# A change to a kernel

A Trainium2 kernel in Tile. Each change is traced through the code before it is run; then its result is given, and at the end why.

## The inputs

The reference program's inputs, by name, type and shape:

~~~text
L0_attn_x: float32 [2, 2048, 256]
L0_attn_Wq: float32 [256, 256]
L0_attn_bq: float32 [256]
L0_attn_Wk: float32 [256, 256]
L0_attn_bk: float32 [256]
L0_attn_Wv: float32 [256, 256]
L0_attn_bv: float32 [256]
L0_attn_Wo: float32 [256, 256]
L0_attn_bo: float32 [256]
L0_attn_rel_bias: float32 [32, 16]
L0_attn_W1: float32 [256, 256]
L0_attn_b1: float32 [256]
L0_attn_W2: float32 [256, 256]
L0_attn_b2: float32 [256]
L0_ffn_q_node_w: float32 [15, 256]
L0_ffn_q_node_b: float32 [15]
L0_ffn_q_w1: float32 [16, 256, 64]
L0_ffn_q_b1: float32 [16, 64]
L0_ffn_q_w2: float32 [16, 64, 256]
L0_ffn_q_b2: float32 [16, 256]
L0_ffn_k_node_w: float32 [15, 256]
L0_ffn_k_node_b: float32 [15]
L0_ffn_k_w1: float32 [16, 256, 64]
L0_ffn_k_b1: float32 [16, 64]
L0_ffn_k_w2: float32 [16, 64, 256]
L0_ffn_k_b2: float32 [16, 256]
L0_ffn_v_node_w: float32 [15, 256]
L0_ffn_v_node_b: float32 [15]
L0_ffn_v_w1: float32 [16, 256, 64]
L0_ffn_v_b1: float32 [16, 64]
L0_ffn_v_w2: float32 [16, 64, 256]
L0_ffn_v_b2: float32 [16, 256]
~~~

## The kernel

This version passes the check below. Parts that the changes do not touch are left out, as marked.

~~~python
from contextlib import ExitStack, nullcontext
import numpy as np
import concourse.bass as bass
from concourse import mybir
F32 = mybir.dt.float32
F32R = mybir.dt.float32r
BF = mybir.dt.bfloat16
U32 = mybir.dt.uint32
AF = mybir.ActivationFunctionType
ALU = mybir.AluOpType
AX = mybir.AxisListType
DRAM = bass.MemoryType.DRAM
PSUM = bass.MemoryType.PSUM
P = 128
S = 2048
D = 256
NB = 16
# ... lines 18 to 33 stand in the diff
        self.tc, self.nc, self.I, self.out = tc, tc.nc, I, out
        pool = lambda n, b, **k: ctx.enter_context(tc.tile_pool(name=n, bufs=b, **k))
        self.const = pool("const", 1)
        self.sb = pool("sb", 2)
        self.ps = pool("ps", 2, space=PSUM)
        self.dr = pool("dr", 1, space=DRAM)
        self.st = [dict() for _ in range(2)]
        self.gates, self.wdma = [], None
        dd = lambda n, s, dt=F32: self.dr.tile(s, dt, name=n)
        self.X1 = [dd(f"x1{b}", [S, D]) for b in range(2)]
        self.X2 = [dd(f"x2{b}", [S, D]) for b in range(2)]
        self.H = [dd(f"hh{b}", [S, D]) for b in range(2)]
        self.QD = [dd(f"qd{b}", [2, D, S]) for b in range(2)]
        self.KD = [dd(f"kd{b}", [2, D, S]) for b in range(2)]
        self.VD = [dd(f"vd{b}", [S, NB * VA]) for b in range(2)]
        self.NBD = [dd(f"nbd{b}", [S, D]) for b in range(2)]
# ... lines 50 to 56 stand in the diff
        return self.ps.tile([P, 512], F32, name=name, tag="A", bufs=4)
    def psM(self, name="psM"):
        return self.ps.tile([P, 1024], F32, name=name, tag="M", bufs=2)
    def row(self, name, shape=(P, D)):
        return self.sb.tile(list(shape), F32, name=name, tag="row", bufs=10)
    def setup(self):
        nc, I, c = self.nc, self.I, self.const
        def load(name, shape, src, eng=None):
            t = c.tile(shape, F32, name=name)
            (eng or nc.sync).dma_start(t, src)
            return t
        self.ident = load("ident", [P, P], I["ident"])
        self.nwT = load("nwT", [P, 2, NF * NN], I["node_wT"].rearrange("(c p) n -> p c n", p=P))
        nb = load("nb", [P, NF * NN], I["node_b"].broadcast_to((P, NF * NN)))
        self.nnb = c.tile([P, NF * NN], F32, name="nnb")
        nc.vector.tensor_scalar(self.nnb, nb, -1.0, None, ALU.mult)
        self.iot = load("iot", [P, 64], I["iot"])
        tri32 = load("tri32", [P, P], I["tri"])
        self.tri = c.tile([P, P], BF, name="trib")
        nc.vector.tensor_copy(self.tri, tri32)
        self.onesb = c.tile([P, P], BF, name="onesb")
        nc.vector.memset(self.onesb, 1.0)
        warm = self.row("warm").bitcast(BF)
        nc.vector.memset(warm, 0.0)
# ... lines 81 to 89 stand in the diff
        for k in range(4):
            h = c.tile([P, P], F32, name=f"hid{k}")
            nc.vector.memset(h[64:P, :], 0.0)
            nc.vector.memset(h[64:65, :], 1.0)
            self.hid.append(h)
        self.hidn = 0
        self.wb = []
        for k in range(WB):
            w = c.tile([P, 2, WC], F32, name=f"wb{k}")
            nc.gpsimd.memset(w[64:P, :, W1C:], 0.0)
            self.wb.append(w)
        self.wn = 0
        self.XS = [self.dr.tile([SL, D], F32, name=f"xs{k}") for k in range(2)]
        self.YS = [[self.dr.tile([SL, D], F32, name=f"ys{b}{f}") for f in range(NF)] for b in range(2)]
        self.qka = [None] * 3
    def zero_slots(self, k):
        nc = self.nc
        if k == 0:
# ... lines 108 to 115 stand in the diff
        def load(name, shape, src):
            t = c.tile(shape, F32, name=name)
            nc.sync.dma_start(t, src)
            return t
        ch = "(c p) n -> p c n"
        self.WqT = load("WqT", [P, 2, D], I["WqT"].rearrange(ch, p=P))
        self.WkT = load("WkT", [P, 2, D], I["WkT"].rearrange(ch, p=P))
        self.WvT = load("WvT", [P, 2, D], I["WvT"].rearrange(ch, p=P))
        self.WoT = load("WoT", [P, 2, D], I["WoT"].rearrange(ch, p=P))
        self.bqk = load("bqk", [P, 2, 2], I["bqk"].rearrange("w (c p) -> p w c", p=P))
        self.bv = load("bv", [P, D], I["bv"].broadcast_to((P, D)))
        self.bo = load("bo", [P, D], I["bo"].broadcast_to((P, D)))
        self.b12 = load("b2", [P, D], I["b2"].broadcast_to((P, D)))
        self.rb = load("rb", [P, 2, 16], I["rb2"].broadcast_to((P, 2, 16)))
        self.far = load("far", [P, 2, P], I["farm"])
        ones = c.tile([P, 16], F32, name="ones")
        nc.vector.memset(ones, 1.0)
        zeros = c.tile([P, 16], F32, name="zeros")
        nc.vector.memset(zeros, 0.0)
        self.zrow = self.dr.tile([1, S], F32, name="zrow")
        nc.sync.dma_start(self.zrow.rearrange("o (p a) -> (o p) a", p=P), zeros)
        self.one = self.dr.tile([1, S], F32, name="oned")
        nc.sync.dma_start(self.one.rearrange("o (p a) -> (o p) a", p=P), ones)
        self.w12 = self.sb.tile([P, 4, D], F32, name="w12", tag="h4", bufs=1)
        w1, w2 = self.w12[:, 0:2], self.w12[:, 2:4]
        self.b1 = b1 = self.sb.tile([P, 2], F32, name="b1", tag="b1", bufs=1)
        nc.sync.dma_start(w1, I["W1"].rearrange(ch, p=P))
        nc.sync.dma_start(w2, I["W2T"].rearrange(ch, p=P))
        nc.sync.dma_start(b1, I["b1"].rearrange("o (c p) -> p (o c)", p=P))
        yield
        self.W12 = c.tile([P, 2, D], F32, name="W12")
        for m in range(2):
            ps = self.psT("psw", "bg")
            for k in range(2):
                nc.tensor.matmul(ps[:, :D], w1[:, k, m * P : (m + 1) * P], w2[:, k, :], start=k == 0, stop=k == 1)
            nc.vector.tensor_copy(self.W12[:, m, :], ps[:, :D])
            yield
        ps = self.psT("psw", "bg")
        for k in range(2):
            nc.tensor.matmul(ps[:, :D], b1[:, k : k + 1].broadcast_to((P, P)), w2[:, k, :], start=k == 0, stop=k == 1)
        nc.vector.tensor_tensor(self.b12, ps[:, :D], self.b12, ALU.add)
        yield
    def behind(self):
        return self.tc.issue_after(self.wdma.ins) if self.wdma else nullcontext()
# ... lines 160 to 162 left out
    def stats(self, x, mv):
        st = self.sb.tile([P, 6], F32, name="bnst", tag="bnst", bufs=3)
        self.nc.vector.bn_stats(st, x)
        self.nc.vector.bn_aggr(mv, st)
    def rstd(self, mv, n, eps):
        r = self.sb.tile([P, n], F32, name="rstd", tag=f"rstd{n}", bufs=5)
        v = self.sb.tile([P, n], F32, name="veps", tag=f"veps{n}", bufs=5)
        self.nc.vector.tensor_scalar(v, mv, eps, None, ALU.add)
        self.pool(self.nc.gpsimd.tensor_tensor(r, v, self.mhalf[:, :n], ALU.pow))
        return r
    def route_load(self, b, g, src):
        st = self.st[b]
        xt = self.k4("xn").rearrange("p (i d) -> p i d", i=4)
# ... lines 176 to 189 stand in the diff
            st["bits"] = self.sb.tile([P, NB, NF * NN], BF, name="bits", tag="bits", bufs=1)
        xt = st["xn"][g]
        mv = self.sb.tile([P, 4, 2], F32, name="mv", tag="mv4", bufs=5)
        for i in range(4):
            self.stats(xt[:, i], mv[:, i])
            if i < 3:
# ... lines 196 to 202 stand in the diff
            pt = self.psT("ptr", tag)
            for i in range(4):
                nc.tensor.transpose(pt[:, i * P : (i + 1) * P], xt[:, i, c * P : (c + 1) * P], self.ident)
            nc.scalar.copy(xT[:, c, :], pt)
        yield
        sc = self.psT("psc", "bg")
        for i in range(4):
            for c in range(2):
                nc.tensor.matmul(
                    sc[:, i * 64 : i * 64 + NF * NN], xT[:, c, i * P : (i + 1) * P], self.nwT[:, c, :],
                    start=c == 0, stop=c == 1,
                )
        nc.vector.tensor_tensor(
            st["bits"][:, 4 * g : 4 * g + 4, :],
            sc[:, :256].rearrange("p (i n) -> p i n", i=4)[:, :, : NF * NN],
            self.nnb[:, None, :].broadcast_to((P, 4, NF * NN)),
            ALU.is_ge,
        )
    def route_sort(self, b, f0=0, f1=NF):
        nc, v = self.nc, self.nc.vector
        st = self.st[b]
        n = f1 - f0
        G = NB * n
        bits = st["bits"].rearrange("p i (f n) -> p i f n", f=NF)[:, :, f0:f1]
        def shape(t, s):
            k = "abc"[: len(s) - 1]
            pat = "p (%s) -> p %s" % (" ".join(k), " ".join(k))
            return t[:, : int(np.prod(s[1:]))].rearrange(pat, **dict(zip(k, s[1:])))
        def T(name, s, dt=F32, bufs=1):
            m = int(np.prod(s[1:])) * NF // n
            return shape(self.sb.tile([P, m], dt, name=name, tag=name, bufs=bufs), s)
        def R(n, s):
            return shape(self.k4(n), s)
        cur = None
        for lev in range(4):
            w = 1 << lev
            nx = T(f"oh{lev}", [P, G, 2 * w], BF)
            n4 = nx.rearrange("p (i f) (w t) -> p i f w t", f=n, t=2)
            bl = bits[:, :, :, w - 1 : 2 * w - 1]
            if lev == 0:
                v.tensor_copy(n4[:, :, :, :, 1], bl)
                v.tensor_scalar(n4[:, :, :, :, 0], bl, -1.0, 1.0, ALU.mult, ALU.add)
            else:
                c4 = cur.rearrange("p (i f) w -> p i f w", f=n)
                v.tensor_tensor(n4[:, :, :, :, 1], c4, bl, ALU.mult)
# ... lines 248 to 251 left out
        W = n * NL
        e01 = self.k4("ex").bitcast(BF)
        e01 = [e01[:, 1024 * k : 1024 * k + NB * W] for k in range(2)]
        ex = e01[0]
        v.memset(ex[:, :W], 0.0)
        v.tensor_copy(ex[:, W:], oh[:, : (NB - 1) * W])
        for k in range(4):
            s = W << k
            e2 = e01[(k + 1) % 2]
            v.tensor_copy(e2[:, :s], ex[:, :s])
            v.tensor_tensor(e2[:, s:], ex[:, s:], ex[:, : NB * W - s], ALU.add)
            ex = e2
            yield
        rk = R("rk", [P, NB, W])
        for lo in (0, NB * W // 2):
            ps = self.psT("psr", "bg")
            hi = lo + NB * W // 2
            nc.tensor.matmul(ps[:, : NB * W // 2], self.tri, oh[:, lo:hi], start=True, stop=False)
            nc.tensor.matmul(ps[:, : NB * W // 2], self.onesb, ex[:, lo:hi], start=False, stop=True)
            nc.scalar.copy(rk.rearrange("p i w -> p (i w)")[:, lo:hi], ps[:, : NB * W // 2])
            yield
        psn = self.psT("psn", "bg")
        nc.tensor.matmul(psn[:, :W], self.onesb, ex[:, (NB - 1) * W :], start=True, stop=False)
        nc.tensor.matmul(psn[:, :W], self.onesb, oh[:, (NB - 1) * W :], start=False, stop=True)
        yield
        cnt = T("cnt", [P, W])
# ... lines 278 to 284 stand in the diff
        yield
        inc = T("inc0", [P, n, NL])
        v.tensor_copy(inc, oc)
        for k in range(4):
            s = 1 << k
            i2 = T(f"inc{(k + 1) % 2}", [P, n, NL])
            v.tensor_copy(i2[:, :, :s], inc[:, :, :s])
            v.tensor_tensor(i2[:, :, s:], inc[:, :, s:], inc[:, :, : NL - s], ALU.add)
            inc = i2
        yield
# ... lines 295 to 307 stand in the diff
        v.tensor_tensor(t1.rearrange("p i w -> p (i w)"), t1.rearrange("p i w -> p (i w)"), oh, ALU.mult)
        yield
        sl = T("sl", [P, G])
        v.tensor_reduce(sl, t1.rearrange("p i (f l) -> p (i f) l", f=n), AX.X, ALU.add)
        pos = T("pos", [P, NB, n], U32, 4)
        v.tensor_copy(pos.rearrange("p i f -> p (i f)"), sl)
        for f in range(f0, f1):
            st["pos", f] = pos[:, :, f - f0 : f - f0 + 1]
# ... lines 316 to 335 stand in the diff
        tc, st = self.tc, self.st[b]
        ws = st.setdefault(("ws", f, st["ph", f]), [])
        with ExitStack() as after:
            for g in self.gates + [m.ins for m in ws[:1]]:
                after.enter_context(tc.issue_after(g))
            m = self.nc.gpsimd.indirect_dma_start(
                out=self.xs(b, f), out_offset=bass.IndirectOffsetOnAxis(ap=st["pos", f][:, i], axis=0),
                in_=st["xn"][i // 4][:, i % 4], in_offset=None,
            )
        key = f"xs{f}_{b}_{st['ph', f]}"
        tc.declare_no_dep(m.ins, group=key, reason="the rows are distinct slots")
        tc.add_to_no_dep_group(key, m.ins)
# ... lines 348 to 407 stand in the diff
                after.enter_context(self.tc.issue_after(g))
            self.gathered = self.nc.gpsimd.indirect_dma_start(
                out=t, out_offset=None, in_=self.YS[b][f],
                in_offset=bass.IndirectOffsetOnAxis(ap=self.st[b]["pos", f][:, i], axis=0),
            )
    def ffn_kst(self, b, i):
        st = self.st[b]
        if i % 4 == 0:
            st["kst", i // 4] = self.k4("kst").rearrange("p (i d) -> p i d", i=4)
        self.ungather(b, FK, i, st["kst", i // 4][:, i % 4])
    def ffn_k(self, b, i0):
        nc, st = self.nc, self.st[b]
        j = i0 // 4
        if i0 % 4 == 0:
            for n in ("kh", "kl"):
                st[n, j] = self.k4(n).bitcast(F32R).rearrange("p (c k) -> p c k", c=2)
        pt = self.psT("pkt")
        p4 = pt.rearrange("p (c i t) -> p c i t", c=2, i=2)
        for k in range(2):
            for c in range(2):
                nc.tensor.transpose(p4[:, c, k], st["kst", j][:, i0 % 4 + k, c * P : (c + 1) * P], self.ident)
        ks = slice(i0 % 4 * P, (i0 % 4 + 2) * P)
        p3 = pt.rearrange("p (c k) -> p c k", c=2)
        kh, kl = st["kh", j][:, :, ks], st["kl", j][:, :, ks]
        nc.scalar.copy(kh, p3)
        nc.vector.tensor_tensor(kl, p3, kh.bitcast(F32), ALU.subtract)
    def ffn_vst(self, b, i):
        st = self.st[b]
        if i % 4 == 0:
            st["vst", i // 4] = self.k4("vst").rearrange("p (i d) -> p i d", i=4)
        self.ungather(b, FV, i, st["vst", i // 4][:, i % 4])
    def ffn_v(self, b, i):
        nc, st = self.nc, self.st[b]
        j = i // 4
        if i % 4 == 0:
            for n in ("vh", "vl"):
                st[n, j] = self.k4(n).bitcast(F32R).rearrange("p (i d) -> p i d", i=4)
# ... lines 445 to 452 left out
        nc.scalar.copy(vh, vr)
        nc.vector.tensor_tensor(vl, vr, vh.bitcast(F32), ALU.subtract)
    def ffn_s(self, b, i):
        nc, st = self.nc, self.st[b]
# ... lines 457 to 459 left out
        pt = self.psT("pqt", "A")
# ... lines 461 to 495 left out
    def ffn_o(self, b, i, src, dst):
        nc, st = self.nc, self.st[b]
# ... lines 498 to 501 left out
        def tr(g):
            tp = self.psT("ppt", "A")
            for k in range(4):
                kb = 4 * g + k
                nc.tensor.transpose(tp[:, k * P : (k + 1) * P], pr[kb // 8][:, kb % 8 * P : (kb % 8 + 1) * P], self.ident)
            ph = self.sb.tile([P, 512], F32R, name="ph", tag="ph", bufs=3)
            pl = self.sb.tile([P, 512], F32R, name="pl", tag="pl", bufs=3)
            nc.scalar.copy(ph, tp)
            nc.vector.tensor_tensor(pl, tp, ph.bitcast(F32), ALU.subtract)
            return ph, pl
        def mm(g, ph, pl):
            for k in range(4):
                kb = 4 * g + k
                for n, (p, r) in enumerate(((ph, "vh"), (ph, "vl"), (pl, "vh"))):
                    nc.tensor.matmul(
                        acc[:, :D], p[:, k * P : (k + 1) * P], st[r, g][:, k, :],
# ... lines 518 to 521 left out
        a.append(tr(1))
        yield
        acc = self.psT("oacc", "A")
        mm(0, *a[0])
        yield
        for g in range(2, 4):
            a.append(tr(g))
# ... lines 529 to 533 left out
        z = self.sb.tile([P, 1], F32, name="z", tag="z", bufs=2)
        nc.vector.tensor_reduce(z, z2, AX.X, ALU.add)
        nc.vector.tensor_scalar(z, z, 2.0, None, ALU.mult)
        nc.vector.reciprocal(z, z)
        o = self.row("o")
        nc.vector.scalar_tensor_tensor(o, acc[:, :D], z, xr, ALU.mult, ALU.add)
        nc.sync.dma_start(dst[i * P : (i + 1) * P], o)
    def mid_prep(self, b, g):
        nc = self.nc
        h = self.sb.tile([P, 4, D], F32, name="h", tag="h4", bufs=1)
        nc.sync.dma_start(h, self.X1[b][g * 512 : (g + 1) * 512].rearrange("(i p) d -> p i d", p=P))
        yield
        mv = self.sb.tile([P, 4, 2], F32, name="mv", tag="mv4", bufs=5)
        for i in range(4):
            self.stats(h[:, i], mv[:, i])
            if i < 3:
# ... lines 550 to 556 stand in the diff
            pt = self.psT("pht", "bg")
            for i in range(4):
                nc.tensor.transpose(pt[:, i * P : (i + 1) * P], h[:, i, c * P : (c + 1) * P], self.ident)
            nc.scalar.copy(hT[:, c, :], pt)
        yield
        for i in range(4):
            nc.gpsimd.tensor_tensor(h[:, i], h[:, i], self.bo, ALU.add)
        nc.sync.dma_start(self.H[b][g * 512 : (g + 1) * 512].rearrange("(i p) d -> p i d", p=P), h)
        for w, (wt, dst) in enumerate(((self.WqT, self.QD), (self.WkT, self.KD))):
            for m in range(2):
# ... lines 567 to 573 stand in the diff
                nc.vector.scalar_tensor_tensor(lo, ps, bias, hi.bitcast(F32), ALU.add, ALU.subtract)
                rows = slice(m * P, (m + 1) * P)
                nc.sync.dma_start(dst[b][0, rows, g * 512 : (g + 1) * 512], hi.bitcast(F32))
                nc.sync.dma_start(dst[b][1, rows, g * 512 : (g + 1) * 512], lo.bitcast(F32))
                yield
        for i in range(4):
            ps = self.psT("pv", "bg")
            for c in range(2):
                nc.tensor.matmul(ps[:, :D], hT[:, c, i * P : (i + 1) * P], self.WvT[:, c, :], start=c == 0, stop=c == 1)
            va = self.sb.tile([P, NB, VA], F32, name="va", tag="va", bufs=2)
            nc.gpsimd.memset(va[:, :, 16:17], 1.0)
            nc.vector.tensor_tensor(
                va[:, :, 0:16], ps[:, :D].rearrange("p (c d) -> p c d", d=16),
                self.bv.rearrange("p (c d) -> p c d", d=16), ALU.add,
# ... lines 588 to 591 left out
    def head_load(self, b, h, parts=2):
        nc, st = self.nc, self.st[b]
        v = self.sb.tile([P, NB * VA + 16], F32, name="vv", tag="vv", bufs=3)
        nc.vector.memset(v[:, NB * VA :], 0.0)
        nc.sync.dma_start(v[:, : NB * VA], self.VD[b][h * P : (h + 1) * P])
        st["vv", h] = v
        sl = (b * NB + h) % 3
        if b == 0 and h < 3:
            ts = []
            for k in range(4):
                t = self.k4("qka")
                nc.gpsimd.memset(t, 0.0)
                if k >= 2:
                    nc.sync.dma_start(t[48:49], self.one[:, :1024])
                ts.append(t.bitcast(F32R))
            self.qka[h] = ts
        qka = self.qka[sl]
        tok = slice(h * P, (h + 1) * P)
        for w, src in ((0, self.QD[b]), (1, self.KD[b])):
            for e in range(2):
                t = qka[2 * w + e].bitcast(F32).rearrange("r (c t) -> r c t", c=8)
                for r, hl in ((0, 0), (16, 1 - w), (32, w)):
                    nc.sync.dma_start(
                        t[r : r + 16], src[hl, e * P : (e + 1) * P, tok].rearrange("(c d) t -> d c t", d=16)
                    )
        for e in range(2):
            nc.sync.dma_start(qka[e][48:49].bitcast(F32), self.zrow[:, :1024])
        st["q", h] = qka
        st["mx", h] = self.sb.tile([P, NB, 4], F32, name="mx", tag="mx", bufs=3)[:, :, :parts]
    def head_max(self, b, h, u):
        nc, st = self.nc, self.st[b]
# ... lines 623 to 635 left out
        nc, st = self.nc, self.st[b]
# ... lines 637 to 648 left out
    def head_exp(self, b, h, kb, wide=False):
        nc, st = self.nc, self.st[b]
        qka = st["q", h]
        st["pt", h, kb] = []
        for k in range(2):
            pt = self.sb.tile([P, 1024], F32, name="pt", tag="P", bufs=6)
            st["pt", h, kb].append(pt)
            pw = self.psM("pst") if wide else None
            for j in range(2):
                js = slice(j * 512, j * 512 + 512)
# ... lines 659 to 667 left out
    def head_pv(self, b, h, kb):
        nc, st = self.nc, self.st[b]
# ... lines 670 to 672 left out
        pt = st.pop(("pt", h, kb))
# ... lines 674 to 680 left out
        nc, st = self.nc, self.st[b]
# ... lines 682 to 712 left out
    def head_out(self, b, h):
        nc, st, v = self.nc, self.st[b], self.nc.vector
# ... lines 715 to 729 left out
        pt = self.psT("pot", "bg")
# ... lines 731 to 741 left out
        for x, y, wt, nm in ((a, hb, self.WoT, "pwo"), (hb, nb, self.W12, "pw12")):
# ... lines 743 to 746 left out
            xT = row("aT")
            nc.scalar.copy(xT, tp[:, :D])
            if x is hb:
                self.pool(nc.gpsimd.tensor_tensor(nb, hb, self.b12, ALU.add))
            yield
            ps = self.psT(nm, "bg")
            for c in range(2):
                nc.tensor.matmul(ps[:, :D], xT[:, c * P : (c + 1) * P], wt[:, c, :], start=c == 0, stop=c == 1)
            v.tensor_tensor(a, ps[:, :D], y, ALU.add)
            mv = self.sb.tile([P, 2], F32, name="mv1", tag="mv1", bufs=2)
            self.stats(a, mv)
            r = self.sb.tile([P, 1], F32, name="r1", tag="r1", bufs=2)
            self.pool(nc.gpsimd.tensor_tensor(r, mv[:, 1:2], self.mhalf[:, :1], ALU.pow))
            yield
            v.tensor_scalar(y, a, mv[:, 0:1], r, ALU.subtract, ALU.mult)
        nc.gpsimd.tensor_tensor(x1, x1, nb, ALU.add)
        nc.sync.dma_start(self.X2[b][tok], x1)
class Plan:
    def __init__(self):
        self.steps, self.n = [], 0
    def add(self, t, f):
        self.steps.append((t, len(self.steps), f))
        self.n = -1
    def spread(self, fs, t0, t1):
        for k, f in enumerate(fs):
            self.add(t0 + (t1 - t0) * k / len(fs), f)
    def gen(self, g, ts):
        for t in ts:
            self.add(t, lambda: next(g, None))
# ... lines 776 to 782 left out
    def flush(self):
        self.run(float("inf"))
def line(t0, t1, n):
    return [t0 + (t1 - t0) * k / n for k in range(n)]
def build(tc, I, out):
    with ExitStack() as ctx:
        n = Net(tc, ctx, I, out)
        xin = [I["x"][b * S : (b + 1) * S] for b in range(2)]
        xout = [out[b * S : (b + 1) * S] for b in range(2)]
        manual = lambda: tc.manual_schedule(engines={mybir.EngineType.PE, mybir.EngineType.Activation, mybir.EngineType.DVE})
# ... lines 793 to 808 stand in the diff
            N = len(blocks)
            o = [n.ffn_o(b, i, src, dst) for b, i, src, dst in blocks]
            s = [n.ffn_s(b, i) for b, i, _, _ in blocks]
            pos = [0.0]
            def go(k, part, g, cost):
                next(g, None)
                pos[0] += cost
                for f in hooks.get((k, part), ()):
                    f()
                plan.run(pos[0])
# ... lines 819 to 825 stand in the diff
                yield
                for k in range(2):
                    for p in range(6):
                        next(s[k])
# ... lines 830 to 834 left out
            def loop():
                for k in range(N):
                    pos[0] = float(k)
                    go(k, "S0a", S(k + 2), 0.105)
                    go(k, "tr1", o[k], 0.035)
                    go(k, "mm0", o[k], 0.105)
                    go(k, "S0b", S(k + 2), 0.105)
                    if k > 0:
                        go(k, "q", S(k + 3), 0.02)
                    go(k, "tr2", o[k], 0.035)
                    go(k, "S1a", S(k + 2), 0.105)
                    go(k, "tr3", o[k], 0.035)
                    go(k, "S1b", S(k + 2), 0.105)
                    go(k, "mm1", o[k], 0.105)
                    go(k, "mm2", o[k], 0.105)
# ... lines 850 to 856 stand in the diff
            return [lambda i=i: n.ffn_v(b, i) for i in range(4 * j, 4 * j + 4)]
# ... lines 858 to 871 stand in the diff
            for g in range(4):
                gg = n.route_group(b, g, "A")
                put(t0 + (t1 - t0) * g / 4, lambda gg=gg: list(gg))
            if b:
                put(t2, lambda: list(n.route_sort(b)))
                return
            k, qv = n.route_sort(b, 0, 1), n.route_sort(b, 1, NF)
            for j, g in enumerate((k, qv)):
# ... lines 880 to 885 left out
        pa = Plan()
        ha = change(pa)
        start, loop = stage(blocks(xin, n.X1), pa, ha)
        put(0, lambda: xload(0, xin[0]))
        put(1, n.setup)
        sroute(0, 2, 12, 12)
        plan.spread([lambda k=k: n.zero_slots(k) for k in range(2)], 4, 5)
# ... lines 893 to 900 stand in the diff
        put(56, lambda: xload(1, xin[1]))
        sroute(1, 84, 100, 104)
        plan.spread([lambda i=i: n.ffn_kst(0, i) for i in range(NB)], 100, 110)
        plan.spread(keys(0), 120, 130)
        plan.spread([lambda i=i: n.ffn_vst(0, i) for i in range(NB)], 144, 160)
        for j in range(4):
            plan.spread(values(0, j), 164 + 2 * j, 166 + 2 * j)
        plan.gen(start(), line(190, 200, 20))
        plan.flush()
        with manual():
            n.gates = [n.gathered.ins, n.gathered.ins]
# ... lines 912 to 930 stand in the diff
            pa.spread([lambda: next(maxs[1])()] * (2 * LEAD), 30.8, 32)
            loop()
            pa.flush()
            pb, pc = Plan(), Plan()
            hc = change(pc)
            start, loop = stage(blocks(n.X2, xout), pc, hc)
            start = start()
            prep(pb, 1, 3, 0.2, 0.6)
            for g in range(4):
                pb.add(4 * g + 4.9, lambda g=g: n.route_load(0, g, n.X2[0]))
                route(pb, 0, g, 4 * g + 5.2, 0.6)
            sort(pb, 0, 18, 20)
            for f, t in zip(ORDER[0], (20, 21.1, 24.4)):
                pb.spread(scatters(0, f), t, t + 1)
            mlps(pb, 0, ((21.7, 24.5), (24.5, 27.5), (27.5, 30.6)))
            pb.spread([lambda i=i: n.ffn_kst(0, i) for i in range(NB)], 25, 27)
            pb.spread([lambda i=i: n.ffn_vst(0, i) for i in range(8)], 28, 29)
            for g, t in enumerate((26, 27.5, 29.2)):
                pb.add(t, lambda g=g: n.route_load(1, g, n.X2[1]))
                route(pb, 1, g, t + 0.3, 0.4)
            pb.spread(keys(0), 31.1, 31.6)
            pb.spread([lambda i=i: n.ffn_vst(0, i) for i in range(8, NB)], 31.6, 31.9)
            pb.gen(start, (31.5, 31.7, 31.76, 31.82, 31.88))
            nout = {0: 1, 2: 1, 3: 1, 5: 1, 6: 1, 8: 1, 9: 1, 10: 1, 12: 1}
            pv = None
            for s, (b, h) in enumerate(seq):
# ... lines 957 to 961 left out
                for kb in range(NB):
# ... lines 963 to 976 left out
                    if s + 1 < NH:
                        if kb in (15 - LEAD, 16 - LEAD):
                            next(shift[s + 1], None)
                        if kb in (4, 8, 11, 13):
                            next(bias[s + 1], None)
                    if kb == 1 and s + 2 < NH:
                        n.head_load(*seq[s + 2])
# ... lines 984 to 987 left out
            v = sum((values(0, j) for j in range(4)), [])
            for k, _ in enumerate(start):
# ... lines 990 to 993 left out
            pc.gen(outs[-1], line(0, 1.2, 9))
            pc.add(1.35, lambda: n.route_load(1, 3, n.X2[1]))
            route(pc, 1, 3, 1.65, 1)
            sort(pc, 1, 2.8, 4, 0, 1)
# ... lines 998 to 1004 stand in the diff
def _bucket(n):
    m = abs(n)
    r = m if m < 8 else 7 + sum(m >= t for t in _BT)
    return min(r, 15) + (16 if n < 0 else 0)
def host(inputs):
    a = {k: np.ascontiguousarray(v) for k, v in inputs.items()}
    A = lambda n: a["L0_attn_" + n]
    Fn = lambda p, n: a[f"L0_ffn_{p}_{n}"]
    f32 = np.float32
    order = ("k", "v", "q")
    I = {}
# ... lines 1016 to 1022 stand in the diff
        wt[f, :, :, 64:128] = w1[:, P:]
        wt[f, :, :64, 128] = b1
# ... lines 1025 to 1031 stand in the diff
    I["W2T"] = A("W2").T
    I["bqk"] = np.stack([A("bq"), A("bk")])
    for n in ("bv", "bo", "b1", "b2"):
        I[n] = A(n)[None]
    rb = A("rel_bias")
    I["rb2"] = np.stack([rb[31], rb[15]])[None]
    kp, dl, qp = np.meshgrid(np.arange(P), np.arange(-1, 2), np.arange(P), indexing="ij")
    bk = np.vectorize(_bucket)(kp + 128 * dl - qp)
    I["toep"] = np.moveaxis(rb[bk], -1, 0)
    tt = np.arange(P) // 8
    dt = tt[None, :] - tt[:, None]
    I["farm"] = np.stack([dt >= 2, dt <= -2], 1).astype(f32)
# ... lines 1044 to 1056 stand in the diff
    import concourse.tile as _tile
    from concourse.bass_utils import run_bass_kernel_spmd as _run
    nc = _bacc.Bacc("TRN2", target_bir_lowering=False, num_devices=1)
    arrays = host(inputs)
    I = {n: nc.dram_tensor(n, v.shape, mybir.dt.from_np(v.dtype), kind="ExternalInput").ap() for n, v in arrays.items()}
    out = nc.dram_tensor("out", (2 * S, D), F32, kind="ExternalOutput").ap()
# ... lines 1063 to 1065 left out
    return np.asarray(r.results[0]["out"]).reshape(2, S, D)
~~~

## The check

Each version is built for the chip and then run in the instruction-level simulator with its race detector on. The run must end, and the outputs must be finite and agree with the reference within bounds. A version can fail by a data race, a semaphore race, a deadlock, NaN or inf, wrong values, a read of memory that it has not written, or a refusal by the build. The simulator fills memory that was never written with NaN and refuses most reads of bytes that still belong to an earlier tile. Tile gives a tile its slot at its first write; tiles of one tag take their slots in the order in which the code first writes them, while other ready work may be reordered; a deadlock over slots is found when the kernel is built. The race detector takes semaphore waits and drains, with what follows from them, as order. Queue order serves between TensorE's matmuls and transposes, except in the row-tile case below; on another engine it does not order a compute instruction's write after an earlier compute instruction's read, whatever the distance. It also counts as data races, when nothing orders them, two engines on one PSUM bank and 32-partition quadrant, reads included; two matmuls from different row tiles of one tiling mode into one bank and quadrant; and two Pool instructions in which different Q7 cores both read or both write the same 16 partitions, the cores being counted from each operand's start partition. A wait on an engine's compute instruction covers its earlier compute instructions. Most reads of SBUF or PSUM bytes last written under another tensor's name are refused, padding included.

## Change 1, to the kernel above

~~~diff
--- before.py
+++ after.py
@@ -18,16 +18,21 @@
 NF = 3
 NL = 16
 NN = 15
-NT = 31
+TS = 64
+NT = 48
 NOV = NT - NL
-SL = NT * P
+SL = NT * TS
+NU = NT // 4
 W1C = 132
 WC = W1C + D
-WB = 4
+WB = 6
 VA = 17
 FK, FV, FQ = 0, 1, 2
 LEAD = 3
 NWARM = 16
+VT = 14.3
+SA = ((2.5, 5.5), (5.5, 9), (9, 13.5))
+SC = ((6, 8.6), (8.6, 11.4), (11.4, 14.1))
 ORDER = ((FK, FV, FQ), (FK, FQ, FV))
 class Net:
     def __init__(self, tc, ctx, I, out):
@@ -50,7 +55,7 @@
     def at(self, t):
         self.tc.cur_priority = int(t)
     def k4(self, name):
-        return self.sb.tile([P, 1024], F32, name=name, tag="k4", bufs=22)
+        return self.sb.tile([P, 1024], F32, name=name, tag="k4", bufs=21)
     def psT(self, name="psT", tag="A"):
         if tag == "M":
             return self.psM(name)[:, :512]
@@ -81,9 +86,8 @@
         ps = self.psT("warm")
         for k in range(NWARM):
             nc.tensor.matmul(ps, warm[:, :P], warm, start=True, stop=True)
-        self.iovf = load("iovf", [P, NOV * NL], I["iovf"])
         self.wbase = load("wbase", [P, NF * NOV], I["wbase"])
-        self.il128 = load("il128", [P, NF * NL], I["il128"])
+        self.ilts = load("ilts", [P, NF * NL], I["ilts"])
         self.mhalf = c.tile([P, 16], F32, name="mhalf")
         nc.vector.memset(self.mhalf, -0.5)
         self.hid = []
@@ -108,8 +112,8 @@
             self.zero = self.row("zero")
             nc.gpsimd.memset(self.zero, 0.0)
         x = self.XS[k].rearrange("(a p) d -> p a d", p=P)
-        for a in range(0, NT, 8):
-            m = min(8, NT - a)
+        m = 8
+        for a in range(0, SL // P, m):
             nc.sync.dma_start(x[:, a : a + m], self.zero[:, None, :].broadcast_to((P, m, D)))
     def late_setup(self):
         nc, I, c = self.nc, self.I, self.const
@@ -176,14 +180,14 @@
         st.setdefault("xn", [None] * 4)[g] = xt
         with self.behind():
             self.nc.sync.dma_start(xt, src[g * 512 : (g + 1) * 512].rearrange("(i p) d -> p i d", p=P))
-    def layer_norm(self, x, mv, r):
+    def layer_norm(self, x, mv, r, share):
         for i in range(4):
-            (self.nc.gpsimd if i == 3 else self.nc.vector).tensor_scalar(
+            (self.nc.gpsimd if i == 3 and share else self.nc.vector).tensor_scalar(
                 x[:, i], x[:, i], mv[:, i, 0:1], r[:, i : i + 1], ALU.subtract, ALU.mult
             )
             if i < 2:
                 yield
-    def route_group(self, b, g, tag="bg"):
+    def route_group(self, b, g, tag="bg", share=True):
         nc = self.nc
         st = self.st[b]
         if g == 0:
@@ -196,7 +200,7 @@
                 yield
         r = self.rstd(mv[:, :, 1], 4, 1e-5)
         yield
-        yield from self.layer_norm(xt, mv, r)
+        yield from self.layer_norm(xt, mv, r, share)
         xT = self.k4("xT").rearrange("p (c t) -> p c t", c=2)
         for c in range(2):
             yield
@@ -278,7 +282,7 @@
         v.tensor_copy(cnt, psn[:, :W])
         yield
         il = self.iot[:, 16:32]
-        v.tensor_scalar(cnt, cnt, -64.5, 1 / 128, ALU.add, ALU.mult)
+        v.tensor_scalar(cnt, cnt, -(TS + 1) / 2, 1 / TS, ALU.add, ALU.mult)
         v.tensor_scalar(cnt, cnt, 12582912.0, None, ALU.add)
         oc = T("oc", [P, n, NL])
         v.tensor_scalar(oc.rearrange("p f l -> p (f l)"), cnt, -12582912.0, 0.0, ALU.add, ALU.max)
@@ -295,13 +299,13 @@
         gl = T("gl", [P, n, NL])
         v.tensor_tensor(gl, inc, oc, ALU.subtract)
         v.tensor_tensor(gl, gl, il[:, None, :].broadcast_to((P, n, NL)), ALU.subtract)
-        v.tensor_scalar(gl, gl, 15.0, 128.0, ALU.add, ALU.mult)
+        v.tensor_scalar(gl, gl, NL - 1.0, float(TS), ALU.add, ALU.mult)
         glx = gl.rearrange("p f l -> p (f l)")[:, None, :].broadcast_to((P, NB, W))
         yield
         t1 = R("t1", [P, NB, W])
-        v.scalar_tensor_tensor(t1, rk, 128.0, glx, ALU.is_ge, ALU.mult)
-        yield
-        v.tensor_tensor(rk, rk, self.il128[:, None, :W].broadcast_to((P, NB, W)), ALU.add)
+        v.scalar_tensor_tensor(t1, rk, float(TS), glx, ALU.is_ge, ALU.mult)
+        yield
+        v.tensor_tensor(rk, rk, self.ilts[:, None, :W].broadcast_to((P, NB, W)), ALU.add)
         yield
         v.tensor_tensor(t1, t1, rk, ALU.add)
         yield
@@ -316,20 +320,26 @@
         for f in range(f0, f1):
             st["ph", f] = st.get(("ph", f), 0) + 1
         yield
-        le = R("le", [P, n * NOV, NL])
-        v.tensor_tensor(
-            le.rearrange("p (f t) l -> p f t l", f=n),
-            inc.unsqueeze(2).broadcast_to((P, n, NOV, NL)),
-            self.iovf.rearrange("p (t l) -> p t l", l=NL)[:, None].broadcast_to((P, n, NOV, NL)), ALU.is_le,
-        )
-        yield
         lf = T("lf", [P, n * NOV])
-        v.tensor_reduce(lf, le, AX.X, ALU.add)
-        v.tensor_scalar(lf, lf, 15.0, None, ALU.min)
-        wix = T("wix", [P, n * NOV], U32, 4)
-        v.tensor_tensor(wix, lf, self.wbase[:, f0 * NOV : f1 * NOV], ALU.add)
+        for f in range(n):
+            le = R("le", [P, NOV, NL])
+            v.tensor_tensor(
+                le, inc[:, f : f + 1, :].broadcast_to((P, NOV, NL)),
+                self.iot[:, 16 : 16 + NOV].unsqueeze(2).broadcast_to((P, NOV, NL)), ALU.is_le,
+            )
+            yield
+            v.tensor_reduce(lf[:, f * NOV : (f + 1) * NOV], le, AX.X, ALU.add)
+            yield
+        v.tensor_scalar(lf, lf, NL - 1.0, None, ALU.min)
+        v.tensor_tensor(lf, lf, self.wbase[:, f0 * NOV : f1 * NOV], ALU.add)
+        wix = T("wix", [P, n * NOV // 4], U32, 4)
+        l4 = lf.rearrange("p (a e) -> p e a", e=4)
+        l2 = T("lf2", [P, 2, n * NOV // 4])
+        for e in range(2):
+            v.scalar_tensor_tensor(l2[:, e], l4[:, 2 * e + 1], 64.0, l4[:, 2 * e], ALU.mult, ALU.add)
+        v.scalar_tensor_tensor(wix, l2[:, 1], 4096.0, l2[:, 0], ALU.mult, ALU.add)
         for f in range(f0, f1):
-            st["wix", f] = wix[:, (f - f0) * NOV : (f - f0 + 1) * NOV]
+            st["wix", f] = wix[:, (f - f0) * NOV // 4 : (f - f0 + 1) * NOV // 4]
     def xs(self, b, f):
         return self.XS[(NF * b + ORDER[b].index(f)) % 2]
     def scatter(self, b, f, i):
@@ -348,60 +358,67 @@
         ws.append(m)
     def mlp(self, b, f, u, tags=("bg", "bg", "bg")):
         nc, st = self.nc, self.st[b]
-        ts = [t for t in (2 * u, 2 * u + 1) if t < NT]
-        n = len(ts)
-        xs = self.sb.tile([P, 2, D], F32, name="xs", tag="xs", bufs=3)
-        ld = nc.sync.dma_start(
-            xs[:, :n], self.xs(b, f)[2 * u * P : (2 * u + n) * P].rearrange("(t p) d -> p t d", p=P)
-        )
+        rows = slice(4 * u * TS, 4 * (u + 1) * TS)
+        xs = self.sb.tile([P, 2, D], F32, name="xs", tag="xs", bufs=2)
+        ld = nc.sync.dma_start(xs, self.xs(b, f)[rows].rearrange("(j p) d -> p j d", p=P))
         for m in st["ws", f, st["ph", f]]:
             info = mybir.DependencyInfo(mybir.DependencyClass.Sync, mybir.DependencyReason.DATA)
             self.tc.add_manual_dep(ld.ins, m.ins.name, info, reason="rows of every scatter")
-        w = self.wb[self.wn % WB]
-        w2 = w[:, :, W1C:]
-        self.wn += 1
-        wt = self.I["wt"]
-        if 2 * u < NL:
-            l0 = f * NL + 2 * u
-            nc.sync.dma_start(w[:, :, :W1C], wt[l0 : l0 + 2, :, :W1C].rearrange("t p d -> p t d"))
-            self.wdma = nc.sync.dma_start(w2[0:65], wt[l0 : l0 + 2, :65, W1C:].rearrange("t p d -> p t d"))
-        else:
-            for k, t in enumerate(ts):
-                c = t - NL
+        wt, ws = self.I["wt"], []
+        for j in range(2):
+            w = self.wb[self.wn % WB]
+            self.wn += 1
+            ws.append(w)
+            t = 4 * u + 2 * j
+            if t < NL:
+                l0 = f * NL + t
+                nc.sync.dma_start(w[:, :, :W1C], wt[l0 : l0 + 2, :, :W1C].rearrange("t p d -> p t d"))
+                self.wdma = nc.sync.dma_start(w[0:65, :, W1C:], wt[l0 : l0 + 2, :65, W1C:].rearrange("t p d -> p t d"))
+                continue
+            if j == 0:
+                c = u - NL // 4
                 with self.tc.issue_after(self.wdma.ins):
-                    l = nc.sync.value_load(st["wix", f][0:1, c : c + 1], min_val=f * NL, max_val=f * NL + NL - 1)
+                    lw = nc.sync.value_load(st["wix", f][0:1, c : c + 1], min_val=0, max_val=64**4 - 1)
+            for k in range(2):
+                e = 2 * j + k
+                l = lw // 64**e if e else lw
+                l = l % 64 if e < 3 else l
                 self.wdma = nc.sync.dma_start(w[:, k], wt[bass.ds(l, 1)].rearrange("t p d -> p (t d)"))
         yield
         pt = self.psT("pxt", tags[0])
-        for k in range(n):
+        for j in range(2):
             for c in range(2):
-                nc.tensor.transpose(pt[:, (2 * k + c) * P : (2 * k + c + 1) * P], xs[:, k, c * P : (c + 1) * P], self.ident)
+                m = 2 * j + c
+                nc.tensor.transpose(pt[:, m * P : (m + 1) * P], xs[:, j, c * P : (c + 1) * P], self.ident)
         xT = self.sb.tile([P, 512], F32, name="mxT", tag="mxT", bufs=2)
-        nc.scalar.copy(xT[:, : n * 256], pt[:, : n * 256])
+        nc.scalar.copy(xT, pt)
         yield
         p1 = self.psT("p1", tags[1])
-        for c in range(2):
-            for k in range(n):
+        for j in range(2):
+            for c in range(2):
+                for k in range(2):
+                    m = (4 * j + 2 * c + k) * TS
+                    nc.tensor.matmul(
+                        p1[64 * k : 64 * k + 64, j * TS : (j + 1) * TS], ws[j][:, k, c * 64 : c * 64 + 64], xT[:, m : m + TS],
+                        start=c == 0, stop=c == 1,
+                    )
+        hs = [self.hid[(self.hidn + k) % 4] for k in range(2)]
+        self.hidn += 2
+        for j in range(2):
+            for k in range(2):
+                q, js = slice(64 * k, 64 * k + 64), slice(j * TS, (j + 1) * TS)
+                nc.scalar.activation(hs[k][0:64, js], p1[q, js], AF.Relu, bias=ws[j][q, k, P : P + 1])
+        yield
+        p2 = self.psT("p2", tags[2])
+        for j in range(2):
+            for k in range(2):
                 nc.tensor.matmul(
-                    p1[64 * k : 64 * k + 64, :P], w[:, k, c * 64 : c * 64 + 64], xT[:, (2 * k + c) * P : (2 * k + c + 1) * P],
-                    start=c == 0, stop=c == 1,
+                    p2[64 * k : 64 * k + 64, j * D : (j + 1) * D], hs[k][:, j * TS : (j + 1) * TS], ws[j][:, k, W1C:],
+                    start=True, stop=True,
                 )
-        hs = []
-        for k in range(n):
-            h = self.hid[self.hidn % 4]
-            self.hidn += 1
-            q = slice(64 * k, 64 * k + 64)
-            nc.scalar.activation(h[0:64, :], p1[q, :P], AF.Relu, bias=w[q, k, P : P + 1])
-            hs.append(h)
-        yield
-        p2 = self.psT("p2", tags[2])
-        for k in range(n):
-            nc.tensor.matmul(p2[:, k * D : (k + 1) * D], hs[k], w2[:, k, :], start=True, stop=True)
         y = self.sb.tile([P, 2, D], F32, name="y", tag="ys", bufs=2)
-        nc.scalar.copy(y[:, :n].rearrange("p t d -> p (t d)"), p2[:, : n * D])
-        nc.sync.dma_start(
-            self.YS[b][f][2 * u * P : (2 * u + n) * P].rearrange("(t p) d -> p t d", p=P), y[:, :n]
-        )
+        nc.scalar.copy(y.rearrange("p j d -> p (j d)"), p2)
+        nc.sync.dma_start(self.YS[b][f][rows].rearrange("(j p) d -> p j d", p=P), y)
     def ungather(self, b, f, i, t):
         with ExitStack() as after:
             for g in self.gates:
@@ -550,7 +567,7 @@
                 yield
         r = self.rstd(mv[:, :, 1], 4, 1e-5)
         yield
-        yield from self.layer_norm(h, mv, r)
+        yield from self.layer_norm(h, mv, r, False)
         hT = self.k4("hT").rearrange("p (c t) -> p c t", c=2)
         for c in range(2):
             yield
@@ -567,7 +584,7 @@
                 ps = self.psT("pqk", "bg")
                 for c in range(2):
                     nc.tensor.matmul(ps, wt[:, c, m * P : (m + 1) * P], hT[:, c, :], start=c == 0, stop=c == 1)
-                hi = self.sb.tile([P, 512], F32R, name="qhi", tag="xs", bufs=3)
+                hi = self.sb.tile([P, 512], F32R, name="qhi", tag="xs", bufs=2)
                 lo = self.sb.tile([P, 512], F32R, name="qlo", tag="ys", bufs=2)
                 bias = self.bqk[:, w, m : m + 1]
                 nc.scalar.activation(hi, ps, AF.Identity, bias=bias)
@@ -793,16 +810,16 @@
         def scatters(b, f):
             return [lambda i=i: n.scatter(b, f, i) for i in range(NB)]
         def route(p, b, g, t, d=1):
-            p.gen(n.route_group(b, g), [t + d * x for x in (0, 0.07, 0.14, 0.21, 0.4, 0.47, 0.54, 0.75, 0.82, 0.95)])
+            p.gen(n.route_group(b, g, share=p is not pc), [t + d * x for x in (0, 0.07, 0.14, 0.21, 0.4, 0.47, 0.54, 0.75, 0.82, 0.95)])
         def prep(p, b, g, t, d=1):
-            ts = (0, 0.25, 0.3, 0.35, 0.4, 0.62, 0.67, 0.72, 0.9, 0.96, 1.03, 1.1, 1.2, 1.3, 1.4, 1.48, 1.56, 1.64, 1.7)
+            ts = (0, 0.3, 0.36, 0.42, 0.48, 0.66, 0.73, 0.8, 1.08, 1.16, 1.25, 1.33, 1.41, 1.49, 1.56, 1.63, 1.7, 1.8)
             p.gen(n.mid_prep(b, g), [t + d * x for x in ts])
         def sort(p, b, t0, t1, f0=0, f1=NF):
-            p.gen(n.route_sort(b, f0, f1), [t0 + (t1 - t0) * (k + 2 * (k > 7) + (k > 10)) / 28 for k in range(25)])
+            p.gen(n.route_sort(b, f0, f1), [t0 + (t1 - t0) * (k + 2 * (k > 7) + (k > 10)) / 27 for k in range(24 + 2 * (f1 - f0))])
         def mlps(p, b, spans):
             for f, (t0, t1) in zip(ORDER[b], spans):
-                d = (t1 - t0) / 16
-                for u in range(16):
+                d = (t1 - t0) / NU
+                for u in range(NU):
                     t = t0 + u * d
                     p.gen(n.mlp(b, f, u), [t - 3 * d, t - 1.33 * d, t - 0.67 * d, t])
         def stage(blocks, plan, hooks):
@@ -819,7 +836,7 @@
             none = iter(())
             S = lambda k: s[k] if k < N else none
             def start():
-                for k in range(5):
+                for k in range(4):
                     next(s[k])
                 for k in range(2):
                     next(s[k])
@@ -850,7 +867,7 @@
                     go(k, "exp0", S(k + 2), 0)
                     go(k, "tr0", o[k + 1] if k + 1 < N else none, 0.035)
                     go(k, "exp1", S(k + 2), 0)
-                    go(k, "g", S(k + 5), 0)
+                    go(k, "g", S(k + 4), 0)
                     go(k, "mm3", o[k], 0.1)
             return start, loop
         def values(b, j):
@@ -858,14 +875,13 @@
         def keys(b):
             return [lambda i=i: n.ffn_k(b, i) for i in range(0, NB, 2)]
         def change(p):
-            k, v = keys(1), [values(1, j) for j in range(4)]
+            k = keys(1)
             p.spread([lambda i=i: n.ffn_kst(1, i) for i in range(NB)], 9.5, 13)
-            p.spread([lambda i=i: n.ffn_vst(1, i) for i in range(8)], 13.6, 14.4)
-            p.spread([lambda i=i: n.ffn_vst(1, i) for i in range(8, NB)], 14.6, 15.4)
-            return {
-                (13, "mm3"): k[0:4], (14, "S0a"): k[4:6], (14, "tr1"): k[6:8],
-                (15, "S1b"): v[0], (15, "mm3"): v[1], (16, "S0a"): v[2], (16, "mm0"): v[3],
-            }
+            p.spread([lambda i=i: n.ffn_vst(1, i) for i in range(8)], VT, VT + 0.7)
+            p.spread([lambda i=i: n.ffn_vst(1, i) for i in range(8, NB)], max(14.6, VT + 0.7), VT + 1.4)
+            for j, t in enumerate((15.7, 15.85, 16.1, 16.3)):
+                p.spread(values(1, j), t, t + 0.1)
+            return {(13, "mm3"): k[0:4], (14, "S0a"): k[4:6], (14, "tr1"): k[6:8]}
         plan = Plan()
         put = plan.add
         def sroute(b, t0, t1, t2):
@@ -893,8 +909,8 @@
         for f, t in zip(ORDER[0], (30, 50, 98)):
             plan.spread(scatters(0, f), t, t + 16)
         for j, f in enumerate(ORDER[0]):
-            dt = 45 / 16
-            for u in range(16):
+            dt = 45 / NU
+            for u in range(NU):
                 g = n.mlp(0, f, u, ("M", "A", "A"))
                 t = 52 + 45 * j + u * dt
                 plan.gen(g, [max(52 + 45 * j, t - 2 * dt)] + [t + k * dt / 3 for k in range(3)])
@@ -912,19 +928,19 @@
             for f, t in zip(ORDER[1], (0, 1.3, 5.5)):
                 pa.spread(scatters(1, f), t, t + 1.3)
             pa.gen(n.late_setup(), (0.2, 1, 1.2, 1.4))
-            mlps(pa, 1, ((2.5, 5.5), (5.5, 8.5), (8.5, 12)))
+            mlps(pa, 1, SA)
             for g in range(4):
-                prep(pa, 0, g, 16.2 + 1.4 * g)
+                prep(pa, 0, g, 16.2 + 1.75 * g)
             for g in range(3):
-                prep(pa, 1, g, (23, 25, 28.2)[g])
+                prep(pa, 1, g, (23.3, 25.1, 28.2)[g])
             seq = [(b, h) for b in range(2) for h in range(NB)]
             NH = len(seq)
             bias = [n.head_bias(b, h) for b, h in seq]
             shift = [n.head_shift(b, h) for b, h in seq]
             outs = [n.head_out(b, h) for b, h in seq]
             maxs = [iter([lambda s=s, u=u: n.head_max(*seq[s], u) for u in range(32)]) for s in range(NH)]
-            pa.add(18.2, lambda: n.head_load(0, 0, 4))
-            pa.gen(bias[0], (18.3, 20, 20.4, 20.6))
+            pa.add(18.4, lambda: n.head_load(0, 0, 4))
+            pa.gen(bias[0], (18.5, 20, 20.4, 20.6))
             pa.spread([lambda u=u: n.head_max(0, 0, u) for u in range(64)], 19, 30)
             pa.gen(shift[0], (30.5, 30.8))
             pa.add(30.3, lambda: n.head_load(0, 1))
@@ -998,7 +1014,7 @@
             sort(pc, 1, 4, 6, 1, NF)
             for f, t in zip(ORDER[1], (4, 6, 7.8)):
                 pc.spread(scatters(1, f), t, t + 1.2)
-            mlps(pc, 1, ((6, 8.4), (8.4, 10.8), (10.8, 13.2)))
+            mlps(pc, 1, SC)
             loop()
             pc.flush()
 _BT = (8, 12, 16, 23, 32, 46, 64, 91)
@@ -1016,7 +1032,7 @@
     I["x"] = A("x").reshape(2 * S, D)
     I["node_wT"] = np.concatenate([Fn(p, "node_w") for p in order], 0).T
     I["node_b"] = np.concatenate([Fn(p, "node_b") for p in order], 0)[None]
-    wt = np.zeros((NF, NL, P, WC), f32)
+    wt = np.zeros((64 // NL, NL, P, WC), f32)
     for f, p in enumerate(order):
         w1, b1, w2, b2 = (Fn(p, n) for n in ("w1", "b1", "w2", "b2"))
         wt[f, :, :, 0:64] = w1[:, :P]
@@ -1025,7 +1041,7 @@
         wt[f, :, 64:, 128] = b1
         wt[f, :, :64, W1C:] = w2
         wt[f, :, 64, W1C:] = b2
-    I["wt"] = wt.reshape(NF * NL, P, WC)
+    I["wt"] = wt.reshape(64, P, WC)
     for n in ("Wq", "Wk", "Wv", "Wo"):
         I[n + "T"] = A(n).T
     I["W1"] = A("W1")
@@ -1044,13 +1060,10 @@
     I["ident"] = np.eye(P, dtype=f32)
     I["tri"] = np.triu(np.ones((P, P), f32), 1)
     io = np.zeros((P, 64), f32)
-    io[:, 0:15] = 128.0 * np.arange(1, 16)
-    io[:, 16:32] = np.arange(16)
-    io[:, 32] = np.arange(P)
+    io[:, 16 : 16 + NOV] = np.arange(NOV)
     I["iot"] = io
-    I["iovf"] = np.tile(np.repeat(np.arange(NOV), NL).astype(f32), (P, 1))
     I["wbase"] = np.tile(NL * np.repeat(np.arange(NF), NOV), (P, 1)).astype(f32)
-    I["il128"] = np.tile(128.0 * np.arange(NL), (P, NF)).astype(f32)
+    I["ilts"] = np.tile(float(TS) * np.arange(NL), (P, NF)).astype(f32)
     return {k: np.ascontiguousarray(v) for k, v in I.items()}
 def kernel(**inputs):
     import concourse.bacc as _bacc
~~~

### Trace

1. The hunks in order.
- Constants: `TS = 64`, `NT = 48`, so `NOV` 32, `SL` 3072, `NU` 12; `WB` 4 to 6; `VT`, `SA`, `SC` are new.
- `k4`: tag "k4" 22 to 21 slots.
- setup and zero_slots: `iovf` goes, `il128` becomes `ilts`, `m = 8`.
- layer_norm and route_group: the `share` flag picks Pool or DVE.
- route_sort: 64-row arithmetic, one `le` per f, four leaf numbers packed in `wix`, new tag "lf2".
- mlp: four 64-row tiles per call, two `wb` buffers per call, tag "xs" 3 to 2, PSUM column tiles at 0 and 64.
- mid_prep: "xs" bufs 2.
- Plan: prep 18 times, sort 24+2n times, `NU` calls, lookahead 4, new `change`, moved preps and head load.
- host: `wt` padded to 64 leaves, `iot` 16:48.

2. Sort arithmetic. Count 64 gives 31.5/64 = 0.492, rounded to 0; 65 gives 0.508, rounded to 1; 0 gives -1, clamped to 0. For rank ≥ 64 the slot is rank + 64·(excl + 15), so rank 64 with excl 0 lands at 1024 = 16·64. At most 32 + 15 = 47 tiles are used, under 48. `zero_slots` covers 24 row blocks in 8s. Closed.

3. Packing. Is it exact? The largest leaf is 47; 47·64+47 = 3055; 3055·4096+3055 = 12,516,335, below 2^24, where the Trainium skill's Vector engine page puts the exactness limit. `c = u - NL // 4` runs 0..7 against 8 columns. Decoding with `// 64**e` and `% 64` gives 0..63, inside the padded `wt`. `iot[:, 16:48]` is loaded from host data. Closed.

4. mlp PSUM. For p1, the j=0 groups (start at c=0, stop at c=1) finish before the j=1 starts clear bits, so no open group is broken. Outputs at partitions 0 and 64 with K=128 are different column tiles. In p2 every group is a single matmul. `hid` rows 64 up hold 1 then 0; `wt` row 64 holds b2. The W2 rows 65 up are zeroed by memset or come from the zero-padded full row. Closed.

5. wb rotation. Two buffers per call and six in all, so call u+3 reuses call u's. Its load is at `t - 3 * d`, nominally equal to call u's last step `t`. In `SA[0]`, d = 0.25 is exact and a tie falls to the lower index, call u. For d = 3.5/12 rounding may put the load first in the program, and call u's W2 matmul would then read new weights. The sort inside `run` is left out, so this is only a possible wrong value.

6. Generator lengths. Sort had 25 steps; one yield is replaced by 2n, giving 24+2n. The pos step is k=19: 18 + 2·22/27 = 19.63, before the scatter at 20. The final n=3 step is at 20.37, before the first mlp load at 21.7 - 0.7 = 21.0. In pc the FK last load is at 8.383 - 0.65 = 7.73, before the FV scatter at 7.8 into the same XS. Prep has at most 18 working steps. Closed.

7. SBUF. `wb` adds 6208 bytes; k4 removes 4096, xs 2048 and iovf 960; small tiles roughly balance. The total does not grow.

8. k4 in pa. The b=0 keys (`kh`, `kl`, j 0..3) hold 8 slots and the values 8. With four `xn` of batch 1 that is 20 until 6.8. kst at 9.5–13 gives 20. The vst loads now begin at 14.3, after S(15) is issued in k=13 and the hooks at (13, "mm3"), so key slots are freed first. After 18.4 the peak is 16 + 4 `qka` + 1 `hT` = 21, which is exactly full. It fits.

9. k4 in pb. Near 29.2 there are 12 qka + 4 kst + 2 vst + 3 xn = 21. The xT of route(1,2) is first written at 29.8. Whether head 29's `qka` is released by then depends on left-out lines. This is not settled by the printed code.

10. k4 in pc. `stage(blocks(n.X2, xout), pc, hc)` runs batch 0 first. At 2.8 the tiles kh, kl, vh, vl of batch 0 are all live: S(k+2) reads every key tile until k=13, and `mm` reads `st[r, g]` until block 15. That is 16 slots. `route_load(1, 3, ...)` at 1.35 completes four `xn` of batch 1. These are live until the scatters at 4..9, the first of which need `pos` from this sort. That makes 20. The xT at 2.4 is the 21st and is then released. One slot is left for `sort(pc, 1, 2.8, 4, 0, 1)`.

11. Demand inside route_sort. `e01` takes slot 21. `rk = R("rk", ...)` is first written by `nc.scalar.copy(rk...)`. Could it wait for `ex` to be released? Possibly: the psn matmuls need only PE and another PSUM tile, so the ACT copy might wait for them. After that `rk` holds slot 21.

12. Next is `t1 = R("t1", [P, NB, W])`, first written by `v.scalar_tensor_tensor(t1, rk, float(TS), glx, ...)`. Can `rk` be free by then? No: the same instruction reads rk, then `v.tensor_tensor(rk, rk, self.ilts...)` and `v.tensor_tensor(t1, t1, rk, ALU.add)` use it. Both tiles must be live at once: 16 + 4 + 2 = 22 against `bufs=21`. Slicing to W=16 does not help, since R always takes a whole k4 slot.

13. Could another slot be freed while t1 waits? The `xn` slots need the scatters, which need `pos`, which needs t1. The key and value slots need later ffn blocks, whose DVE work (`nc.vector.tensor_tensor(pl, tp, ...)`) follows t1 on an engine named in `manual_schedule`. Every release therefore stands behind t1. The old 22 slots held exactly this demand, so the removed slot is the one needed. Left-out users of k4 could only add to the count.

14. Weighing. The slot cycle at t1 in pc is met on every schedule and is found at build, ahead of the possible wb overwrite of step 5, which would need a run. The packing, PSUM groups and row arithmetic hold. The forecast is a deadlock over k4 slots.

Verdict before the run: it deadlocks (chance of passing: 14 in 100).

### Result

The version deadlocked.

~~~text
DeadlockException: Deadlock detected!
Tile t1_29317 (needed by I-29318, InstTensorScalarPtr from kernel.py::306) is waiting for a slot of tag 'k4' of pool 'sb' (bufs=21); all of that tag's slots are held by kh_28142, kh_28196, kh_28245, kh_28299, kl_28143, kl_28197, kl_28246, kl_28300, rk_29231, vh_28566, vh_28590, vh_28617, vh_28632, vl_28567, vl_28591, vl_28618, vl_28633, xn_24736, xn_25809, xn_27063, xn_28893.
If the tiles on a line above must be live at the same time, raise bufs= for their tag or give some of them another tag.
  line 1076, in kernel: with _tile.TileContext(nc, schedule_with_timeline_sim=True) as tc:
~~~

## Trying a fix

Step 12 found it: t1_29317 waits while rk_29231, four xn (24736, 25809, 27063, 28893) and sixteen kh, kl, vh, vl tiles hold all 21 k4 slots. For n below NF, ex, rk and t1 fit one slot, which also spares rk the wait for ex.

~~~diff
--- before.py
+++ after.py
@@ -255,6 +255,7 @@
         oh = cur.rearrange("p g l -> p (g l)")
         W = n * NL
-        e01 = self.k4("ex").bitcast(BF)
-        e01 = [e01[:, 1024 * k : 1024 * k + NB * W] for k in range(2)]
+        work = self.k4("ex")
+        e01 = work.bitcast(BF)
+        e01 = [e01[:, k * NB * W : (k + 1) * NB * W] for k in range(2)]
         ex = e01[0]
         v.memset(ex[:, :W], 0.0)
@@ -267,5 +268,5 @@
             ex = e2
             yield
-        rk = R("rk", [P, NB, W])
+        rk = shape(work[:, NB * W :], [P, NB, W]) if n < NF else R("rk", [P, NB, W])
         for lo in (0, NB * W // 2):
             ps = self.psT("psr", "bg")
@@ -303,5 +304,5 @@
         glx = gl.rearrange("p f l -> p (f l)")[:, None, :].broadcast_to((P, NB, W))
         yield
-        t1 = R("t1", [P, NB, W])
+        t1 = shape(work, [P, NB, W]) if n < NF else R("t1", [P, NB, W])
         v.scalar_tensor_tensor(t1, rk, float(TS), glx, ALU.is_ge, ALU.mult)
         yield
~~~

With n = 2 the first 512 words hold both ex buffers and later t1, the last 512 hold rk; n = 1 needs half of that. The pc sorts then peak at 20 + 1 = 21 slots, and le follows the release. SBUF does not grow. Overlapping BF and F32 views in one tile are the new risk; later k4 demand in pc and the tie at the wb loads of step 5 remain. Chance of passing: 70 in 100.

The patched version gave wrong values.

~~~text
output 0 (2, 2048, 256): relative error 4.881e-01 (under 2e-2 is asked for); farthest at (0, 1204, 34): 13.15121078491211 for 1.0420931577682495
~~~

### A second try, on top of the first

The first fault is gone: the build found no slot deadlock, and a hidden fault in the values shows. The message names batch 0, row 1204 only. Each mlp call takes two of six wb buffers, so a load must follow the last step of the call three before. mlps loads at t - 3 * d. In pb the first spans give d = 2.8/12 and 3/12: the second leaf set's load falls at 24.5 - 0.75 = 23.75, but call 9 of the first reads its W2 at 24.5 - 0.7 = 23.8, from overwritten weights. SA and SC slip likewise. A lead of 2 * d clears every boundary, the steepest being 8.25 after 8.125 in SA. In pc it moves the last FK load to 8.383 - 0.433 = 7.95, so the FV scatter into that XS must move from 7.8 to 8.

~~~diff
--- before.py
+++ after.py
@@ -823,5 +823,5 @@
                 for u in range(NU):
                     t = t0 + u * d
-                    p.gen(n.mlp(b, f, u), [t - 3 * d, t - 1.33 * d, t - 0.67 * d, t])
+                    p.gen(n.mlp(b, f, u), [t - 2 * d, t - 1.33 * d, t - 0.67 * d, t])
         def stage(blocks, plan, hooks):
             N = len(blocks)
@@ -1014,5 +1014,5 @@
             sort(pc, 1, 2.8, 4, 0, 1)
             sort(pc, 1, 4, 6, 1, NF)
-            for f, t in zip(ORDER[1], (4, 6, 7.8)):
+            for f, t in zip(ORDER[1], (4, 6, 8)):
                 pc.spread(scatters(1, f), t, t + 1.2)
             mlps(pc, 1, SC)
~~~

Within a span the load now follows the old reader by d, and at boundaries 3d exceeds 2d' everywhere. The FV scatter at 8 follows the FK load at 7.95; it ends by 9.2, before kst at 9.5, so k4 demand does not rise. No buffer is added. What remains is a second cause of wrong values, such as the shared work tile, or a changed order that blocks a queue. Chance of passing: 80 in 100.

The patched version passed the check.

The pass confirms the two patches together. The shift of the FV scatter to 8 was not tested alone, and the patched version was not run on a chip. Both faults are cured, not silenced. Given up are `d` of weight-load lead and 0.2 of the scatter's. "SA and SC slip likewise" is too wide: at SC's second border the load, 10.725, follows the last step, 10.7. The first plan needed no mending: its last step stands at `t + 2 * dt / 3`, and the load of the call three later stands at `t + dt`, after it.

## Why change 1 failed

A tile waits for a slot of its tag, and the build stops when every holder's release lies behind that tile; the rule comes from the message and the check. `rk` and `t1` meet in one instruction, so separate tiles need two slots at once. Before the change the 22 slots of `k4` protected this sort.

The run of the first patch showed a second fault. Tile orders conflicting accesses as the code writes them. A load written ahead of a reader of the same buffer therefore replaces what that reader sees, in good order and with no race to report. For buffers that the kernel itself rotates, like `wb`, the next user's load must stand in the code after the last reader. Before the change each call took one of four buffers, so call u+4 reused call u's. At a border the old last step stood `4 * d` before it and the new load `3 * d` with the new span's `d`, which kept the order in every printed span. With three calls to a turn only `3 * d` stood against it.

On a chip. The build stops while the instructions are being ordered, so no program exists and nothing reaches a chip.

The trace in hindsight. The forecast of a deadlock was right. Steps 10, 12 and 13 decided it: the first two supply the count, and the third shows that no holder can be released first. Step 5 saw the rotation but is false at the borders between spans. There the next span's first load uses its own `d`: from `SA[0]` to `SA[1]`, where that is larger, it stands at 5.5 - 0.875 = 4.625, ahead of the last step at 4.75 of the call whose buffers it reuses, and not in a tie. That was a certain order in the printed times, not only a possible rounding. The build stopped before it could show; wrong values appeared once the deadlock was gone, and the patched version passes with the shorter lead. The tie within a span was not tested apart from the borders.

The result settles step 11's doubt, since `rk` has a slot and no `ex` tile is listed. It also settles step 9's, since the build got past that point with 21 slots. Step 9 rested on left-out lines; step 6's position of `pos` and its count for prep did too, and step 10's batch order rests on the unprinted body of `blocks`. Step 6's margin of 7.73 before 7.8 held for the lead of `3 * d` only, so the shorter lead needed the scatter moved with it.

To carry over. When a change lowers the slot count of a shared tag, list the tiles of that tag live at the fullest point of each stage, including any two that one instruction reads and writes, and ask whether each holder's release depends on the waiting tile. When it also alters a rotation of buffers, compare each load with the last reader of its buffer at the borders between spans too, where the step length changes.
